# A change to a kernel

A Trainium2 kernel in raw Bass. Each change is traced through the code before it is run; then its result is given, and at the end why.

## The inputs

From the reference program:

~~~python
kernel_name = 'mk_gps_d1_gnn_r64_01d85c'
~~~

The reference program's inputs, by name, type and shape:

~~~text
x: float32 [50000, 256]
src: int32 [12500]
dst: int32 [12500]
edge_attr_64: float32 [12500, 64]
edge_weight: float32 [12500]
node_type_100: int32 [50000]
L0_gnn_embed_table: float32 [100, 256]
L0_gnn_W_dist: float32 [64, 256]
L0_gnn_b_dist: float32 [256]
L0_gnn_W_comb: float32 [512, 256]
L0_gnn_b_comb: float32 [256]
L0_mix_t: float32 [4]
L0_mix_w_qkv: float32 [256, 384]
L0_mix_mem_kv: float32 [2, 4, 32, 4]
L0_mix_w_out: float32 [128, 256]
L0_mix_b_out: float32 [256]
L0_mix_g_out: float32 [256]
L0_mix_g_pre: float32 [256]
L0_ffn_attention_mask: float32 [8, 1, 1, 64]
L0_ffn_wr: float32 [256, 1]
L0_ffn_br: float32 [1]
L0_ffn_w1: float32 [256, 1024]
L0_ffn_b1: float32 [1024]
L0_ffn_w2: float32 [1024, 256]
L0_ffn_b2: float32 [256]
~~~

## The kernel

This version passes the check below. Parts that the changes do not touch are left out, as marked.

~~~python
from contextlib import ExitStack
import numpy as np
import concourse.bass as bass
from concourse import mybir
F32 = mybir.dt.float32
BF16 = mybir.dt.bfloat16
I32 = mybir.dt.int32
ALU = mybir.AluOpType
ACT = mybir.ActivationFunctionType
AX = mybir.AxisListType
P = 128
J = 4
BLOCK = P * J
LN_EPS = 1e-5
RMS_FLOOR = 1e-12
CUTOFF = 5.0
FAR = float(1 << 20)
LOWEST = -3.0e38
class Step:
    def __init__(self, i, base):
        self.i, self.base = i, base
    def __add__(self, k):
        return Step(self.i, self.base + k)
    def __sub__(self, k):
        return Step(self.i, self.base - k)
    def of(self, scale, per):
        here = self.base // per * scale
        return here if self.i is None else self.i * (4 // per * scale) + here
    @property
    def n(self):
        return self.of(1, 1)
    def ring(self, k):
        return self.base % k
    def within(self, count):
        return self.i is not None or 0 <= self.base < count
    def is_last(self, count):
        return self.i is None and self.base == count - 1
def run_steps(eng, first, last, loop_from, loop_to, body):
    for n in range(first, loop_from):
        body(Step(None, n))
    with eng.Fori(0, (loop_to - loop_from) // 4) as i:
        for v in range(4):
            body(Step(i, loop_from + v))
    for n in range(loop_to, last + 1):
        body(Step(None, n))
def graph_layer(nc, a, out):
    x_d = a["x"]
    N, C = x_d.shape
    E = a["src"].shape[0]
    RBF = a["edge_attr_64"].shape[1]
    HID = a["L0_mix_w_out"].shape[0]
    HEADS = a["L0_mix_mem_kv"].shape[1]
    DH = HID // HEADS
    MEM = a["L0_mix_mem_kv"].shape[3]
    SPECIES = a["L0_gnn_embed_table"].shape[0]
    FF = a["L0_ffn_w1"].shape[1]
    NB = -(-N // BLOCK)
    COLS = NB * J
    TAIL = (N - (NB - 1) * BLOCK) // J
    NT = -(-E // P)
    assert C == 2 * P and HID == P and N % J == 0 and 0 < TAIL < P and NT == NB and NB % 2 == 0
    FULL_LANES, LAST_LANE = E // NT, E % NT
    K_SEL = N // 2 - 1
    NC = -(-K_SEL // BLOCK)
    LISTED = NC * J
    SLOTS = E + 1
    TABLE = -(-(SLOTS + P) // P) * P
    FK = FF // P
    REL = J + 1
    HI_LO = ((0, 0), (1, 0), (0, 1))
    ctx = ExitStack()
    with ctx:
        def sb(name, shape, dt=F32):
            return ctx.enter_context(nc.sbuf_tensor(name, shape, dt))
        def sem(name):
            return ctx.enter_context(nc.semaphore(name))
        ident = sb("ident", [P, P])
        ones = sb("ones", [P, P])
        ones_b = sb("ones_b", [P, P], BF16)
        bias_tmp = sb("bias_tmp", [P, C], BF16)
        before = sb("before", [P, P])
# ... lines 82 to 86 left out
        half_neg = sb("half_neg", [P, 16])
# ... lines 88 to 96 left out
        bias_b = sb("bias_b", [P, 3, C], BF16)
        b1_c = sb("b1_c", [P, FK])
        gout_r = sb("gout_r", [P, C])
        wr_r = sb("wr_r", [P, C])
# ... lines 101 to 104 left out
        g_f = sb("g_f", [P, C])
# ... lines 106 to 109 left out
        stat2 = sb("stat2", [P, COLS, 4])
# ... lines 111 to 113 left out
        AREA = 35000
        area = sb("area", [P, AREA])
        class Layout:
            def __init__(self):
                self.at = 0
            def __call__(self, *dims, dt=F32):
                size = int(np.prod(dims))
                words = size // 2 if dt == BF16 else size
                v = area[:, self.at:self.at + words]
                self.at += words
                assert self.at <= AREA, self.at
                if dt != F32:
                    v = v.bitcast(dt)
                names = " ".join(f"d{k}" for k in range(len(dims)))
                kw = {f"d{k}": dims[k] for k in range(len(dims))}
                return v.rearrange(f"p ({names}) -> p {names}", **kw) if len(dims) > 1 else v
        la = Layout()
        x_r = la(4, J, C)
# ... lines 132 to 188 left out
        lb = Layout()
        lb(4, J, C)
        xn = lb(2, J, C)
        s_b = lb(4, J, C)
        ag = lb(2, J, C)
        xs_b = lb(2, 2, 2, BLOCK, dt=BF16)
        q_e = lb(2, BLOCK)
        q_t = lb(2, BLOCK)
# ... lines 197 to 200 left out
        dot_junk = lb(J, C)
        sumsq = lb(4, J)
        mix_r = lb(4, 4, J)
        x1 = lb(2, J, C)
        o_b = lb(2, J, C)
        bn_b = lb(J, 6)
        ln_b = lb(2, 8, J)
        powb_in = lb(2, 2, J)
        powb_out = lb(2, 2, J)
# ... lines 210 to 244 left out
        slot_tab = nc.dram_tensor("slot_tab", [NB * BLOCK, 1], I32, kind="Internal").ap()
        agg_tab = nc.dram_tensor("agg_tab", [TABLE, C], F32, kind="Internal").ap()
        row_tab = nc.dram_tensor("row_tab", [NB * BLOCK, 4], F32, kind="Internal").ap()
        psum = [ctx.enter_context(nc.psum_tensor(f"bank{k}", [P, 512], F32)) for k in range(8)]
# ... lines 249 to 309 left out
        s_ready = sem("s_ready")
# ... lines 311 to 314 left out
        comb_ready = sem("comb_ready")
# ... lines 316 to 318 left out
        q_scaled = sem("q_scaled")
        qt_ps = sem("qt_ps")
        qt_ready = sem("qt_ready")
        mix_ready = sem("mix_ready")
        sumsq_ready = sem("sumsq_ready")
        powb_in_ready = sem("powb_in_ready")
        powb_ready = sem("powb_ready")
        factors_ready = sem("factors_ready")
        mix_used = sem("mix_used")
        u_ready = sem("u_ready")
        x1_ready = sem("x1_ready")
        ln_step = sem("ln_step")
        o_ready = sem("o_ready")
# ... lines 332 to 361 left out
        def wait(eng, s, value):
            if isinstance(value, int):
                if value > 0:
                    eng.wait_ge(s, value)
            else:
                if eng is nc.gpsimd:
                    eng.reg_mov(pool_count, value)
                    eng.wait_ge(constants_ready, 1)
                    eng.wait_ge(s, pool_count)
                else:
                    eng.wait_ge(s, value)
                    eng.wait_ge(constants_ready, 1)
        def rows_of(s, count=NB):
            return TAIL if s.is_last(count) else P
        def x_block(t, s):
            n = rows_of(s)
            rows = s.n * BLOCK
            return t[bass.ds(rows, n * J), :].rearrange("(p j) c -> p j c", j=J)
        LOOP_A = (4, 4 + (NB - 6 - 4) // 4 * 4)
        LOOP_B = (8, 8 + (NB - 4 - 8) // 4 * 4)
        LOOP_C = (4, 4 + (NC - 3 - 4) // 4 * 4)
        N_WEIGHTS = 21
        block = ctx.enter_context(nc.Block())
        @block.sync
        def _(sp):
            def load(dst, src, spread=False):
                sp.dma_start(dst, src, allow_slow_non_contiguous=spread).then_inc(weights_in, 16)
            sp.wait_ge(pool_init, 5)
            n_full = FULL_LANES * NT
            for k, name in enumerate(("dst", "src")):
                sp.dma_start(ends[0:FULL_LANES, k], a[name][0:n_full].rearrange("(p t) -> p t", t=NT)).then_inc(edges_in, 16)
                sp.dma_start(ends[FULL_LANES:FULL_LANES + 1, k, 0:LAST_LANE], a[name][n_full:E].rearrange("(p t) -> p t", p=1)).then_inc(edges_in, 16)
            sp.dma_start(cut[0:FULL_LANES, :], a["edge_weight"][0:n_full].rearrange("(p t) -> p t", t=NT)).then_inc(edges_in, 16)
            sp.dma_start(cut[FULL_LANES:FULL_LANES + 1, 0:LAST_LANE], a["edge_weight"][n_full:E].rearrange("(p t) -> p t", p=1)).then_inc(edges_in, 16)
            load(st_qkv, a["L0_mix_w_qkv"].rearrange("(k p) n -> p k n", p=P))
# ... lines 397 to 415 left out
            load(st_w2, a["L0_ffn_w2"].rearrange("(k p) n -> p k n", p=P))
            sp.dma_start(agg_tab.rearrange("(p r) c -> p r c", p=P), zero.unsqueeze(1).to_broadcast([P, TABLE // P, C])).then_inc(table_zeroed, 16)
            sp.wait_ge(slots_ready, 1)
            sp.dma_start(slot_tab.rearrange("(b p j) o -> p b (j o)", p=P, j=J), slot_i.rearrange("p (b j) -> p b j", j=J)).then_inc(slots_stored, 16)
            def load_a(s):
                if s.within(NB):
                    wait(sp, normed, (s - 3).n)
                    sp.dma_start(x_r[0:rows_of(s), s.ring(4)], x_block(x_d, s)).then_inc(x_in[s.ring(4)], 16)
            run_steps(sp, 0, NB - 1, *LOOP_A, load_a)
            sp.wait_ge(stage_a_done, 1)
            def traffic_b(s):
                ld, st = s + 3, s - 4
                if ld.within(NB):
                    wait(sp, u_ready, (ld - 3).n)
                    sp.dma_start(x_r[0:rows_of(ld), ld.ring(4)], x_block(x_d, ld)).then_inc(xb_in[ld.ring(4)], 16)
                if st.within(NB):
                    wait(sp, o_ready, (st + 1).n)
                    sp.dma_start(x_block(out, st), o_b[0:rows_of(st), st.ring(2)]).then_inc(o_stored[st.ring(2)], 16)
            run_steps(sp, -3, NB + 3, *LOOP_B, traffic_b)
            sp.wait_ge(params_ready, 1)
            sp.dma_start(row_tab.rearrange("(b p j) k -> p b (j k)", p=P, j=J), stat2[:].rearrange("p (b j) k -> p b (j k)", j=J)).then_inc(params_stored, 16)
        @block.gpsimd
        def _(pool):
# ... lines 439 to 461 left out
            def step_a(s):
# ... lines 463 to 478 left out
                if t.within(NT):
# ... lines 480 to 482 left out
                    g.indirect_dma_start(emb[:, k], None, a["L0_gnn_embed_table"],
                                         bass.IndirectOffsetOnAxis(ap=kind_c[:, k:k + 1], axis=0), bounds_check=SPECIES - 1, oob_is_err=False).then_inc(emb_in[k], 16)
                t = s - 2
                if t.within(NT):
# ... lines 487 to 491 left out
            pool.wait_ge(added, 16 * NT)
            pool.wait_ge(stage_a_done, 1)
            def step_b(s):
                t = s - 3
                if t.within(NB + 1):
                    k = t.ring(2)
                    wait(pool, powb_in_ready, t.n + 1)
                    g.tensor_tensor(powb_out[:, k], powb_in[:, k], half_neg[:, 0:2 * J].rearrange("p (a b) -> p a b", a=2), ALU.pow).then_inc(powb_ready, 1)
                t = s + 1
                if t.within(NB):
                    k = t.ring(2)
                    wait(pool, s_ready, (t - 1).n)
                    g.memset(ag[:, k], 0.0).then_inc(ag_zero, 1)
                    wait(pool, ag_zero, t.n + 1)
                    wait(pool, idx_ready, t.n + 1)
                    for j in range(J):
                        g.indirect_dma_start(ag[:, k, j], None, agg_tab, bass.IndirectOffsetOnAxis(ap=idx_b[:, k, j:j + 1], axis=0),
                                             bounds_check=TABLE - 1, oob_is_err=False).then_inc(ag_in[k], 16)
                if s.within(NB):
                    n, k = rows_of(s), s.ring(2)
                    wait(pool, xn_ready, s.n + 1)
                    wait(pool, ag_in[k], s.of(16 * J, 2) + 16 * J)
                    g.tensor_tensor(x_r[0:n, s.ring(4)], x_r[0:n, s.ring(4)], ag[0:n, k], ALU.add).then_inc(s_ready, 1)
                t = s - 1
                if t.within(NB):
                    n, k = rows_of(t), t.ring(2)
                    wait(pool, q_sums, 2 * t.n + 2)
                    wait(pool, q_exp, t.n + 1)
                    v = q_e[0:n, k].rearrange("p (h d) -> p h d", d=DH)
                    g.tensor_tensor(v, v, q_inv[0:n, k].unsqueeze(2).to_broadcast([n, 16, DH]), ALU.mult).then_inc(q_scaled, 1)
            run_steps(pool, -1, NB + 3, *LOOP_B, step_b)
            pool.wait_ge(params_stored, 16)
            for k in range(2):
                pool.wait_ge(o_stored[k], 16 * (NB // 2))
            def step_c(s):
                t = s + 2
                if t.within(NC):
                    k = t.ring(4)
                    wait(pool, cols_c, t.n + 1)
                    wait(pool, scattered[k], t.of(16 * J, 4))
                    for j in range(J):
                        g.indirect_dma_start(g_r[:, k, j], None, out, bass.IndirectOffsetOnAxis(ap=row_c[:, k, j:j + 1], axis=0),
                                             bounds_check=N - 1, oob_is_err=False).then_inc(rows_in[k], 16)
                        g.indirect_dma_start(par[:, k, j], None, row_tab, bass.IndirectOffsetOnAxis(ap=row_c[:, k, j:j + 1], axis=0),
                                             bounds_check=N - 1, oob_is_err=False).then_inc(pars_in[k], 16)
                t = s - 1
                if t.within(NC):
                    k = t.ring(4)
                    wait(pool, y_ready, t.n + 1)
                    for j in range(J):
                        g.indirect_dma_start(out, bass.IndirectOffsetOnAxis(ap=row_c[:, k, j:j + 1], axis=0), g_r[:, k, j], None,
                                             bounds_check=N - 1, oob_is_err=False).then_inc(scattered[k], 16)
# ... lines 544 to 547 left out
        def _(act):
# ... lines 549 to 551 left out
            def step_a(s):
# ... lines 553 to 572 left out
                if b.within(NB):
# ... lines 574 to 578 left out
                    sc.activation(e_t[:, b.ring(2), 0:w], psum[2][:, 0:w], ACT.Exp, bias=neg_max[:, k:k + 1], accum_out=row_sum[:, k:k + 1])
                    sc.activation(decay[:, k:k + 1], run_max[:, (k - 1) % 4:(k - 1) % 4 + 1], ACT.Exp, bias=neg_max[:, k:k + 1]).then_inc(exp_ready, 1)
                t = s - 1
                if t.within(NT):
                    wait(act, merged, t.n + 1)
                    sc.copy(msg_t[:, t.ring(2)], psum[6][:, 0:C]).then_inc(merged_t, 1)
                    wait(act, contrib_ps, t.n + 1)
                    wait(act, added, (t - 1).of(16, 1))
                    sc.copy(contrib[:, t.ring(2)], psum[6][:, C:2 * C]).then_inc(contrib_ready, 1)
            run_steps(act, 0, NB + 1, *LOOP_A, step_a)
            act.wait_ge(g_step, 2)
            sc.activation(mem_e, mem_k[:], ACT.Exp, bias=neg_max[:, (NB - 1) % 4:(NB - 1) % 4 + 1], accum_out=small[:, 8:9]).then_inc(g_act, 1)
            def step_b(s):
                b = s - 2
                if b.within(NB):
                    n = rows_of(b)
                    wait(act, qt_ps, b.n + 1)
                    wait(act, mix_ready, (b - 1).n)
                    sc.copy(q_t[:, b.ring(2)].rearrange("p (j r) -> p j r", j=J)[:, :, 0:n], psum[3][:].rearrange("p (j r) -> p j r", j=J)[:, :, 0:n]).then_inc(qt_ready, 1)
                if s.within(NB):
                    n = rows_of(s)
                    wait(act, xbt_ready, s.n + 1)
                    wait(act, comb_ready, (s - 1).n)
                    for k in range(2):
                        ins = sc.copy(xs_b[:, s.ring(2), 0, k].rearrange("p (j r) -> p j r", j=J)[:, :, 0:n],
                                      psum[k][:].rearrange("p (j r) -> p j r", j=J)[:, :, 0:n])
                    ins.then_inc(bhi_ready, 1)
                b = s + 1
                if b.within(NB):
                    n, k = rows_of(b), b.ring(2)
                    wait(act, xb_in[b.ring(4)], b.of(16, 4) + 16)
                    wait(act, xbt_ready, (b - 1).n)
                    for j in range(J):
                        col = b.n * J + j
                        ins = sc.activation(xn[0:n, k, j], x_r[0:n, b.ring(4), j], ACT.Identity, scale=inv_sd[0:n, bass.ds(col, 1)], bias=shift[0:n, bass.ds(col, 1)])
                    ins.then_inc(xn_ready, 1)
                b = s - 1
                if b.within(NB):
                    n, k = rows_of(b), b.ring(2)
                    wait(act, qmax_step, 2 * b.n + 2)
                    for j in range(J):
                        col = b.n * J + j
                        ins = sc.activation(q_e[0:n, k, j * P:(j + 1) * P], q_e[0:n, k, j * P:(j + 1) * P], ACT.Exp,
                                            scale=inv_rms[0:n, bass.ds(col, 1)])
                    ins.then_inc(q_exp, 1)
                b = s - 2
                if b.within(NB):
                    n = rows_of(b)
                    wait(act, mix_ready, b.n + 1)
                    for j in range(J):
                        ins = sc.activation(sq_junk[0:n, j], psum[6 + j // 2][0:n, j % 2 * C:(j % 2 + 1) * C], ACT.Square,
                                            accum_out=sumsq[0:n, b.ring(4), j:j + 1])
                    ins.then_inc(sumsq_ready, 1)
                b = s - 4
                if b.within(NB):
                    n, k = rows_of(b), b.ring(2)
                    wait(act, factors_ready, b.n + 1)
                    wait(act, o_stored[k], b.of(16, 2))
                    for j in range(J):
                        ins = sc.activation(o_b[0:n, k, j], x1[0:n, k, j], ACT.Identity, scale=mix_r[0:n, b.ring(4), 2, j:j + 1], bias=mix_r[0:n, b.ring(4), 3, j:j + 1])
                    ins.then_inc(o_ready, 1)
            run_steps(act, -1, NB + 3, *LOOP_B, step_b)
            def step_c(s):
                if s.within(NC):
                    for m in range(FK):
                        wait(act, h_ps, s.of(FK, 1) + m + 1)
                        wait(act, h_lo, s.of(FK, 1) + m - 3)
                        sc.activation(h_f[:, m % 4], psum[2 + m % 4][:], ACT.Gelu_apprx_tanh, bias=b1_c[:, m:m + 1]).then_inc(h_act, 1)
                b = s + 1
                if b.within(NC):
                    wait(act, ct_ready, b.n + 1)
                    wait(act, h_ps, (b - 1).of(FK, 1))
                    for k in range(2):
                        ins = sc.copy(xs_c[:, b.ring(2), 0, k], psum[k][:])
                    ins.then_inc(chi_ready, 1)
            run_steps(act, -1, NC - 1, *LOOP_C, step_c)
        @block.vector
        def _(dve):
            v = nc.vector
            def split(parts, whole, done=None):
                v.tensor_copy(parts[0], whole).then_inc(dve_init, 1)
                split.count += 1
                dve.wait_ge(dve_init, split.count)
                ins = v.tensor_tensor(parts[1], whole, parts[0], ALU.subtract)
                return ins
            split.count = 0
            def chain(ins):
                ins.then_inc(dve_init, 1)
                split.count += 1
                dve.wait_ge(dve_init, split.count)
# ... lines 669 to 706 left out
            def hot(t, k, used):
                if used is not None:
                    wait(dve, hot_used, used)
                v.tensor_scalar(hot_p[:, k], iota_c[:, 0:P], dst_p[:, bass.ds(t, 1)], None, ALU.is_equal)
                v.tensor_scalar(hot_c[:, k], iota_c[:, 0:COLS], dst_c[:, bass.ds(t, 1)], None, ALU.is_equal).then_inc(hot_ready, 1)
# ... lines 712 to 822 left out
                        def part(t):
                            return t.rearrange("p (j r) -> p j r", j=J)[:, :, 0:n]
# ... lines 825 to 885 left out
            dve.wait_ge(g_ps, 4)
            v.tensor_scalar(g_f[:], psum[3][:, 0:C], small[:, 4:5], None, ALU.mult).then_inc(g_ready, 1)
            dve.wait_ge(added, 16 * NT)
            v.tensor_copy(small[:, 5:6], small[:, 4:5]).then_inc(stage_a_done, 1)
            def step_b(s):
                b = s + 2
                if b.within(NB):
                    k = b.ring(2)
                    wait(dve, ag_in[k], b.of(16 * J, 2))
                    v.tensor_copy(idx_b[:, k], agg_row[:, bass.ds(b.n * J, J)]).then_inc(idx_ready, 1)
                b = s - 3
                if b.within(NB + 1):
                    if b.within(NB):
                        wait(dve, sumsq_ready, b.n + 1)
                    v.tensor_scalar(powb_in[:, b.ring(2), 0], sumsq[:, b.ring(4)], 1.0 / C, RMS_FLOOR ** 2 / C, ALU.mult, ALU.max).then_inc(powb_in_ready, 1)
                if s.within(NB):
                    n = rows_of(s)
                    wait(dve, xbt_ready, s.n + 1)
                    wait(dve, bhi_ready, s.n + 1)
                    def part(t):
                        return t.rearrange("p (j r) -> p j r", j=J)[:, :, 0:n]
# ... lines 907 to 910 left out
                if b.within(NB):
                    n, k = rows_of(b), b.ring(2)
                    wait(dve, q_ready, b.n + 1)
                    q4 = psum[2][0:n, :].rearrange("p (h d) -> p h d", d=DH)
                    v.tensor_reduce(q_max[0:n, k], q4, AX.X, ALU.max).then_inc(qmax_step, 1)
                    wait(dve, qmax_step, 2 * b.n + 1)
                    wait(dve, qt_ps, (b - 1).n)
                    v.tensor_tensor(q_e[0:n, k].rearrange("p (h d) -> p h d", d=DH), q4, q_max[0:n, k].unsqueeze(2).to_broadcast([n, 16, DH]), ALU.subtract).then_inc(qmax_step, 1)
                b = s - 4
                if b.within(NB):
                    k4, cols = b.ring(4), bass.ds(b.n * J, J)
                    mr, lb_, r = mix_r[:, k4], ln_b[:, b.ring(2)], powb_out[:, s.ring(2) ^ 1, 1]
                    wait(dve, powb_ready, b.n + 2)
                    v.tensor_scalar(mr[:, 2], r, 1.0, None, ALU.add)
                    v.scalar_tensor_tensor(mr[:, 3], lb_[:, 0], -0.5, r, ALU.mult, ALU.mult).then_inc(factors_ready, 1)
                    v.tensor_copy(stat2[:, cols, 1], r)
                b = s - 3
                if b.within(NB):
                    n, k4 = rows_of(b), b.ring(4)
                    wait(dve, powb_ready, b.n + 1)
                    wait(dve, o_ready, (b - 1).n)
                    for j in range(J):
                        ins = v.scalar_tensor_tensor(x1[0:n, b.ring(2), j], psum[6 + j // 2][0:n, j % 2 * C:(j % 2 + 1) * C], powb_out[0:n, b.ring(2), 0, j:j + 1], gout_r[0:n],
                                                     ALU.mult, ALU.mult)
                    ins.then_inc(mix_used, 1)
                b = s - 1
                if b.within(NB):
                    n, k = rows_of(b), b.ring(2)
                    wait(dve, q_exp, b.n + 1)
                    v.tensor_reduce(q_sum[0:n, k], q_e[0:n, k].rearrange("p (h d) -> p h d", d=DH), AX.X, ALU.add).then_inc(q_sums, 1)
                b = s - 3
                if b.within(NB):
                    n, k, k4 = rows_of(b), b.ring(2), b.ring(4)
                    wait(dve, mix_used, b.n + 1)
                    wait(dve, u_ready, b.n + 1)
                    v.tensor_tensor(x1[0:n, k], x1[0:n, k], s_b[0:n, k4], ALU.add).then_inc(x1_ready, 1)
                b = s - 1
                if b.within(NB):
                    n, k = rows_of(b), b.ring(2)
                    wait(dve, q_sums, 2 * b.n + 1)
                    v.reciprocal(q_inv[0:n, k], q_sum[0:n, k]).then_inc(q_sums, 1)
                    wait(dve, comb_ready, b.n + 1)
                    wait(dve, s_ready, b.n + 1)
                    for h in range(2):
                        sv = slice(2 * h, 2 * h + 2)
                        ins = v.tensor_tensor(s_b[0:n, b.ring(4), sv], psum[4 + h][0:n, :].rearrange("p (j c) -> p j c", j=2), x_r[0:n, b.ring(4), sv], ALU.add)
                    ins.then_inc(u_ready, 1)
                b = s - 3
                if b.within(NB):
                    n, k = rows_of(b), b.ring(2)
                    lb_ = ln_b[:, k]
                    wait(dve, x1_ready, b.n + 1)
                    for j in range(J):
                        v.bn_stats(bn_b[0:n, j], x1[0:n, k, j])
                        ins = v.tensor_tensor_reduce(dot_junk[0:n, j], x1[0:n, k, j], wr_r[0:n], 1.0, 0.0, ALU.mult, ALU.add, lb_[0:n, 6, j:j + 1])
                    at = b.of(4, 1)
                    ins.then_inc(ln_step, 1)
                    cols = bass.ds(b.n * J, J)
                    wait(dve, ln_step, at + 1)
                    v.tensor_tensor(lb_[:, 0], bn_b[:, :, 1], bn_b[:, :, 4], ALU.add)
                    v.tensor_tensor(lb_[:, 1], bn_b[:, :, 1], bn_b[:, :, 4], ALU.subtract)
                    v.tensor_tensor(lb_[:, 2], bn_b[:, :, 2], bn_b[:, :, 5], ALU.add).then_inc(ln_step, 1)
                    v.tensor_copy(dot2[:, cols], lb_[:, 6])
                    wait(dve, ln_step, at + 2)
                    v.scalar_tensor_tensor(lb_[:, 3], lb_[:, 1], 0.25, lb_[:, 1], ALU.mult, ALU.mult).then_inc(ln_step, 1)
                    v.tensor_scalar(stat2[:, cols, 0], lb_[:, 0], 0.5, None, ALU.mult)
                    v.tensor_scalar(lb_[:, 4], lb_[:, 2], 1.0 / C, LN_EPS, ALU.mult, ALU.add).then_inc(ln_step, 1)
                    wait(dve, ln_step, at + 4)
                    v.tensor_tensor(powb_in[:, b.ring(2) ^ 1, 1], lb_[:, 4], lb_[:, 3], ALU.add)
            v.memset(powb_in, 1.0)
            v.memset(sumsq, 1.0)
            v.memset(bn_b, 0.0)
            v.memset(ln_b, 0.0)
            chain(v.memset(mix_r, 1.0))
            run_steps(dve, -2, NB + 3, *LOOP_B, step_b)
            dve.wait_ge(factors_ready, NB)
            for k in range(2):
                dve.wait_ge(o_stored[k], 16 * (NB // 2))
# ... lines 989 to 1059 left out
            PER = 512 // (3 * REL)
# ... lines 1061 to 1084 left out
            def step_c(s):
                b = s + 1
                if s.within(NC):
                    k = s.ring(2)
                    wait(dve, y_ps, (s - 1).of(2, 1))
                    for m in range(FK):
                        wait(dve, h_act, s.of(FK, 1) + m + 1)
                        v.tensor_copy(h_s[:, k, 0, m], h_f[:, m % 4]).then_inc(h_hi, 1)
                        wait(dve, h_hi, s.of(FK, 1) + m + 1)
                        v.tensor_tensor(h_s[:, k, 1, m], h_f[:, m % 4], h_s[:, k, 0, m], ALU.subtract).then_inc(h_lo, 1)
                        if m == FK // 2 - 1 and b.within(NC):
                            normalise_c(b)
                        if m == FK - 3 and (s + 2).within(NC):
                            columns_c(s + 2)
                else:
                    if (s + 2).within(NC):
                        columns_c(s + 2)
                    if b.within(NC):
                        normalise_c(b)
                if b.within(NC):
                    wait(dve, ct_ready, b.n + 1)
                    wait(dve, chi_ready, b.n + 1)
                    for h in range(2):
                        ins = v.tensor_tensor(xs_c[:, b.ring(2), 1, h], psum[h][:], xs_c[:, b.ring(2), 0, h], ALU.subtract)
                    ins.then_inc(clo_ready, 1)
                b = s - 1
                if b.within(NC):
                    for h in range(2):
                        finish_c(b, h)
            def columns_c(b):
                k = b.ring(4)
                wait(dve, scattered[k], b.of(16 * J, 4))
                v.tensor_copy(row_c[:, k], list_keep[:, bass.ds(b.n * J, J)]).then_inc(cols_c, 1)
            def normalise_c(b):
                k4, k = b.ring(4), b.ring(2)
                wait(dve, rows_in[k4], b.of(16 * J, 4) + 16 * J)
                wait(dve, pars_in[k4], b.of(16 * J, 4) + 16 * J)
                wait(dve, ct_ready, (b - 1).n)
                for j in range(J):
                    ins = v.tensor_scalar(ln_c[:, k, j], g_r[:, k4, j], par[:, k4, j, 0:1], par[:, k4, j, 1:2], ALU.subtract, ALU.mult)
                ins.then_inc(ln_ready, 1)
            def finish_c(b, h):
                k4 = b.ring(4)
                wait(dve, y_ps, b.of(2, 1) + h + 1)
                for j in (2 * h, 2 * h + 1):
                    row = g_r[:, k4, j]
                    ins = v.scalar_tensor_tensor(row, psum[6 + h][:, j % 2 * C:(j % 2 + 1) * C], par[:, k4, j, 2:3], row, ALU.mult, ALU.add)
                ins.then_inc(y_ready if h else y_half, 1)
            run_steps(dve, -2, NC, *LOOP_C, step_c)
        @block.tensor
        def _(pe):
            t_ = nc.tensor
            def mm(o, lhs, rhs, first, last):
                return t_.matmul(o, lhs, rhs, start=first, stop=last)
            def three(o, lhs, rhs, more=(), open_=True, close=True):
                n = 0
                todo = [(x, y, k) for k in range(2) for x, y in HI_LO]
                for x, y, k in todo:
                    ins = mm(o, lhs(x, k), rhs(y, k), open_ and n == 0, close and n == len(todo) - 1)
                    n += 1
                return ins
            def rank_totals(mask_sums, turn):
                pe.wait_ge(rank_in, turn)
                mm(psum[4][:, 0:NB], before[:], mask_sums, True, True)
                mm(psum[5][:, 0:NB], ones[:], mask_sums, True, True).then_inc(rank_sums, 1)
            pe.wait_ge(constants_ready, 3)
            def count_tile(k, ready, first, last):
                wait(pe, hot_ready, ready)
                ins = mm(psum[7][:, 0:COLS], hot_p[:, k], hot_c[:, k], first, last)
                ins.then_inc(counted if last else hot_used, 1)
# ... lines 1155 to 1229 left out
            t_.transpose(psum[1][0:MEM, 0:P], mem_e, ident[:])
            t_.transpose(psum[1][0:MEM, P:2 * P], mem_v[:], ident[:]).then_inc(g_ps, 1)
            pe.wait_ge(g_step, 3)
            for k in range(2):
                mm(psum[2][:, 0:P], wv_f[:, k], acc_t[:, k], k == 0, False)
            mm(psum[2][:, 0:P], mem_t[0:MEM, 1], mem_t[0:MEM, 0], False, True).then_inc(g_ps, 1)
            pe.wait_ge(g_step, 7)
            pe.wait_ge(en_ready, NB)
            mm(psum[3][:, 0:C], ctx_t, wo_f[:], True, True).then_inc(g_ps, 1)
            pe.wait_ge(stage_a_done, 1)
            def step_b(s):
                b = s - 2
                if b.within(NB):
                    n = rows_of(b)
                    wait(pe, q_scaled, b.n + 1)
                    wait(pe, qt_ready, b.n)
                    for j in range(J):
                        ins = t_.transpose(psum[3][:, j * P:j * P + n], q_e[0:n, b.ring(2), j * P:(j + 1) * P], ident[0:n, 0:n])
                    ins.then_inc(qt_ps, 1)
                if s.within(NB):
                    n = rows_of(s)
                    wait(pe, xn_ready, s.n + 1)
                    wait(pe, blo_ready, s.n)
                    for k in range(2):
                        for j in range(J):
                            ins = t_.transpose(psum[k][:, j * P:j * P + n], xn[0:n, s.ring(2), j, k * P:(k + 1) * P], ident[0:n, 0:n])
                    ins.then_inc(xbt_ready, 1)
                b = s - 1
                if b.within(NB):
                    n, kk = rows_of(b), b.ring(2)
                    wait(pe, bhi_ready, b.n + 1)
                    wait(pe, blo_ready, b.n + 1)
                    wait(pe, qmax_step, b.of(2, 1))
                    for j in range(J):
                        ins = three(psum[2][0:n, j * P:(j + 1) * P], lambda x, k: xs_b[:, kk, x, k, j * P:j * P + n], lambda y, k: wq_s[:, y, k])
                    ins.then_inc(q_ready, 1)
                    wait(pe, u_ready, b.n)
                    for j in range(J):
                        o = psum[4 + j // 2][0:n, j % 2 * C:(j % 2 + 1) * C]
                        three(o, lambda x, k: xs_b[:, kk, x, k, j * P:j * P + n], lambda y, k: wc_s[:, y, k], close=False)
                        ins = mm(o, ones_b[:, 0:n], bias_b[:, 0], False, True)
                    ins.then_inc(comb_ready, 1)
                b = s - 2
                if b.within(NB):
                    n = rows_of(b)
                    wait(pe, qt_ready, b.n + 1)
                    wait(pe, mix_used, b.n)
                    for j in range(J):
                        o = psum[6 + j // 2][0:n, j % 2 * C:(j % 2 + 1) * C]
                        mm(o, q_t[:, b.ring(2), j * P:j * P + n], g_f[:], True, False)
                        ins = mm(o, ones_b[:, 0:n], bias_b[:, 1], False, True)
                    ins.then_inc(mix_ready, 1)
            run_steps(pe, 0, NB + 1, *LOOP_B, step_b)
            pe.wait_ge(t_counts, 1)
            mm(psum[0][:, 0:1], ones[:], small[:, 16:17], True, True).then_inc(t_total, 1)
            with pe.Fori(0, 31) as i:
                wait(pe, t_counts, i + 2)
                mm(psum[0][:, 0:1], ones[:], small[:, 16:17], True, True).then_inc(t_total, 1)
            pe.wait_ge(t_counts, 33)
            mm(psum[0][:, 0:1], ones[:], small[:, 16:17], True, True).then_inc(t_total, 1)
            rank_totals(t_rk[:, 0], 2)
            rank_totals(t_rk[:, 0], 3)
            PER = 512 // (3 * REL)
# ... lines 1293 to 1307 left out
            def step_c(s):
                if s.within(NC):
                    kk = s.ring(2)
                    wait(pe, chi_ready, s.n + 1)
                    wait(pe, clo_ready, s.n + 1)
                    for m in range(FK):
                        wait(pe, h_act, s.of(FK, 1) + m - 3)
                        three(psum[2 + m % 4][:], lambda x, k: w1_s[:, x, k, m * P:(m + 1) * P], lambda y, k: xs_c[:, kk, y, k]).then_inc(h_ps, 1)
                b = s + 1
                if b.within(NC):
                    wait(pe, ln_ready, b.n + 1)
                    wait(pe, clo_ready, b.n)
                    for k in range(2):
                        for j in range(J):
                            ins = t_.transpose(psum[k][:, j * P:(j + 1) * P], ln_c[:, b.ring(2), j, k * P:(k + 1) * P], ident[:])
                    ins.then_inc(ct_ready, 1)
                b = s - 1
                if b.within(NC):
                    kk = b.ring(2)
                    wait(pe, h_lo, b.of(FK, 1) + FK)
                    for h in range(2):
                        wait(pe, y_half if h == 0 else y_ready, b.n)
                        for j in (2 * h, 2 * h + 1):
                            o = psum[6 + h][:, j % 2 * C:(j % 2 + 1) * C]
                            for m in range(FK):
                                for x, y in HI_LO:
                                    mm(o, h_s[:, kk, x, m, j * P:(j + 1) * P], w2_s[:, y, m], m == 0 and (x, y) == (0, 0), False)
                            ins = mm(o, ones_b[:], bias_b[:, 2], False, True)
                        ins.then_inc(y_ps, 1)
            run_steps(pe, -1, NC, *LOOP_C, step_c)
NAMES = ["x", "src", "dst", "edge_attr_64", "edge_weight", "node_type_100", "L0_gnn_embed_table", "L0_gnn_W_dist", "L0_gnn_b_dist", "L0_gnn_W_comb",
         "L0_gnn_b_comb", "L0_mix_w_qkv", "L0_mix_mem_kv", "L0_mix_w_out", "L0_mix_b_out", "L0_mix_g_out", "L0_mix_g_pre", "L0_ffn_wr", "L0_ffn_br",
         "L0_ffn_w1", "L0_ffn_b1", "L0_ffn_w2", "L0_ffn_b2"]
def kernel(**inputs):
    import concourse.bacc as bacc
    from concourse.bass_utils import run_bass_kernel_spmd
    nc = bacc.Bacc("TRN2", target_bir_lowering=False, num_devices=1)
    arrays, args = {}, {}
    for name in NAMES:
        v = np.ascontiguousarray(inputs[name])
        arrays[f"in_{name}"] = v
        args[name] = nc.dram_tensor(f"in_{name}", v.shape, mybir.dt.from_np(v.dtype), kind="ExternalInput").ap()
    out = nc.dram_tensor("layer_out", inputs["x"].shape, F32, kind="ExternalOutput").ap()
    graph_layer(nc, args, out)
    return run_bass_kernel_spmd(nc, [arrays], core_ids=[0]).results[0]["layer_out"]
~~~

## The check

Each version is built for the chip and then run in the instruction-level simulator with its race detector on. The run must end, and the outputs must be finite and agree with the reference within bounds. A version can fail by a data race, a semaphore race, a deadlock, NaN or inf, wrong values, a read of memory that it has not written, or a refusal by the build. The simulator fills memory that was never written with NaN and refuses most reads of bytes that still belong to an earlier tile. The race detector takes semaphore waits and drains, with what follows from them, as order. Queue order serves between TensorE's matmuls and transposes, except in the row-tile case below; on another engine it does not order a compute instruction's write after an earlier compute instruction's read, whatever the distance. It also counts as data races, when nothing orders them, two engines on one PSUM bank and 32-partition quadrant, reads included; two matmuls from different row tiles of one tiling mode into one bank and quadrant; and two Pool instructions in which different Q7 cores both read or both write the same 16 partitions, the cores being counted from each operand's start partition. A wait on an engine's compute instruction covers its earlier compute instructions. Most reads of SBUF or PSUM bytes last written under another tensor's name are refused, padding included.

## Change 1, to the kernel above

~~~diff
--- before.py
+++ after.py
@@ -201,7 +201,7 @@
         dot_junk = lb(J, C)
         sumsq = lb(4, J)
         mix_r = lb(4, 4, J)
-        x1 = lb(2, J, C)
+        x1 = lb(4, J, C)
         o_b = lb(2, J, C)
         bn_b = lb(J, 6)
         ln_b = lb(2, 8, J)
@@ -379,6 +379,7 @@
             return t[bass.ds(rows, n * J), :].rearrange("(p j) c -> p j c", j=J)
         LOOP_A = (4, 4 + (NB - 6 - 4) // 4 * 4)
         LOOP_B = (8, 8 + (NB - 4 - 8) // 4 * 4)
+        LAST_B = NB + 5
         LOOP_C = (4, 4 + (NC - 3 - 4) // 4 * 4)
         N_WEIGHTS = 21
         block = ctx.enter_context(nc.Block())
@@ -424,14 +425,14 @@
             run_steps(sp, 0, NB - 1, *LOOP_A, load_a)
             sp.wait_ge(stage_a_done, 1)
             def traffic_b(s):
-                ld, st = s + 3, s - 4
+                ld, st = s + 3, s - 6
                 if ld.within(NB):
                     wait(sp, u_ready, (ld - 3).n)
                     sp.dma_start(x_r[0:rows_of(ld), ld.ring(4)], x_block(x_d, ld)).then_inc(xb_in[ld.ring(4)], 16)
                 if st.within(NB):
                     wait(sp, o_ready, (st + 1).n)
                     sp.dma_start(x_block(out, st), o_b[0:rows_of(st), st.ring(2)]).then_inc(o_stored[st.ring(2)], 16)
-            run_steps(sp, -3, NB + 3, *LOOP_B, traffic_b)
+            run_steps(sp, -3, LAST_B, *LOOP_B, traffic_b)
             sp.wait_ge(params_ready, 1)
             sp.dma_start(row_tab.rearrange("(b p j) k -> p b (j k)", p=P, j=J), stat2[:].rearrange("p (b j) k -> p b (j k)", j=J)).then_inc(params_stored, 16)
         @block.gpsimd
@@ -492,11 +493,6 @@
             pool.wait_ge(added, 16 * NT)
             pool.wait_ge(stage_a_done, 1)
             def step_b(s):
-                t = s - 3
-                if t.within(NB + 1):
-                    k = t.ring(2)
-                    wait(pool, powb_in_ready, t.n + 1)
-                    g.tensor_tensor(powb_out[:, k], powb_in[:, k], half_neg[:, 0:2 * J].rearrange("p (a b) -> p a b", a=2), ALU.pow).then_inc(powb_ready, 1)
                 t = s + 1
                 if t.within(NB):
                     k = t.ring(2)
@@ -519,7 +515,12 @@
                     wait(pool, q_exp, t.n + 1)
                     v = q_e[0:n, k].rearrange("p (h d) -> p h d", d=DH)
                     g.tensor_tensor(v, v, q_inv[0:n, k].unsqueeze(2).to_broadcast([n, 16, DH]), ALU.mult).then_inc(q_scaled, 1)
-            run_steps(pool, -1, NB + 3, *LOOP_B, step_b)
+                t = s - 3
+                if t.within(NB + 2):
+                    k = (t + 1).ring(2)
+                    wait(pool, powb_in_ready, t.n + 1)
+                    g.tensor_tensor(powb_out[:, k], powb_in[:, k], half_neg[:, 0:2 * J].rearrange("p (a b) -> p a b", a=2), ALU.pow).then_inc(powb_ready, 1)
+            run_steps(pool, -1, LAST_B, *LOOP_B, step_b)
             pool.wait_ge(params_stored, 16)
             for k in range(2):
                 pool.wait_ge(o_stored[k], 16 * (NB // 2))
@@ -589,7 +590,7 @@
             act.wait_ge(g_step, 2)
             sc.activation(mem_e, mem_k[:], ACT.Exp, bias=neg_max[:, (NB - 1) % 4:(NB - 1) % 4 + 1], accum_out=small[:, 8:9]).then_inc(g_act, 1)
             def step_b(s):
-                b = s - 2
+                b = s - 3
                 if b.within(NB):
                     n = rows_of(b)
                     wait(act, qt_ps, b.n + 1)
@@ -621,7 +622,7 @@
                         ins = sc.activation(q_e[0:n, k, j * P:(j + 1) * P], q_e[0:n, k, j * P:(j + 1) * P], ACT.Exp,
                                             scale=inv_rms[0:n, bass.ds(col, 1)])
                     ins.then_inc(q_exp, 1)
-                b = s - 2
+                b = s - 3
                 if b.within(NB):
                     n = rows_of(b)
                     wait(act, mix_ready, b.n + 1)
@@ -629,15 +630,15 @@
                         ins = sc.activation(sq_junk[0:n, j], psum[6 + j // 2][0:n, j % 2 * C:(j % 2 + 1) * C], ACT.Square,
                                             accum_out=sumsq[0:n, b.ring(4), j:j + 1])
                     ins.then_inc(sumsq_ready, 1)
-                b = s - 4
+                b = s - 6
                 if b.within(NB):
                     n, k = rows_of(b), b.ring(2)
                     wait(act, factors_ready, b.n + 1)
                     wait(act, o_stored[k], b.of(16, 2))
                     for j in range(J):
-                        ins = sc.activation(o_b[0:n, k, j], x1[0:n, k, j], ACT.Identity, scale=mix_r[0:n, b.ring(4), 2, j:j + 1], bias=mix_r[0:n, b.ring(4), 3, j:j + 1])
+                        ins = sc.activation(o_b[0:n, k, j], x1[0:n, b.ring(4), j], ACT.Identity, scale=mix_r[0:n, b.ring(4), 2, j:j + 1], bias=mix_r[0:n, b.ring(4), 3, j:j + 1])
                     ins.then_inc(o_ready, 1)
-            run_steps(act, -1, NB + 3, *LOOP_B, step_b)
+            run_steps(act, -1, LAST_B, *LOOP_B, step_b)
             def step_c(s):
                 if s.within(NC):
                     for m in range(FK):
@@ -893,11 +894,32 @@
                     k = b.ring(2)
                     wait(dve, ag_in[k], b.of(16 * J, 2))
                     v.tensor_copy(idx_b[:, k], agg_row[:, bass.ds(b.n * J, J)]).then_inc(idx_ready, 1)
-                b = s - 3
-                if b.within(NB + 1):
-                    if b.within(NB):
-                        wait(dve, sumsq_ready, b.n + 1)
-                    v.tensor_scalar(powb_in[:, b.ring(2), 0], sumsq[:, b.ring(4)], 1.0 / C, RMS_FLOOR ** 2 / C, ALU.mult, ALU.max).then_inc(powb_in_ready, 1)
+                b = s - 2
+                if b.within(NB):
+                    n = rows_of(b)
+                    wait(dve, comb_ready, b.n + 1)
+                    wait(dve, s_ready, b.n + 1)
+                    for h in range(2):
+                        sv = slice(2 * h, 2 * h + 2)
+                        ins = v.tensor_tensor(s_b[0:n, b.ring(4), sv], psum[4 + h][0:n, :].rearrange("p (j c) -> p j c", j=2), x_r[0:n, b.ring(4), sv], ALU.add)
+                    ins.then_inc(u_ready, 1)
+                b = s - 4
+                if b.within(NB):
+                    n = rows_of(b)
+                    wait(dve, powb_ready, b.n + 1)
+                    wait(dve, o_ready, (b - 3).n)
+                    for j in range(J):
+                        ins = v.scalar_tensor_tensor(x1[0:n, b.ring(4), j], psum[6 + j // 2][0:n, j % 2 * C:(j % 2 + 1) * C], powb_out[0:n, (b + 1).ring(2), 0, j:j + 1],
+                                                     gout_r[0:n], ALU.mult, ALU.mult)
+                    ins.then_inc(mix_used, 1)
+                b = s - 6
+                if b.within(NB):
+                    cols = bass.ds(b.n * J, J)
+                    mr, means, rr = mix_r[:, b.ring(4)], ln_b[:, b.ring(2), 0], powb_out[:, (b + 1).ring(2), 1]
+                    wait(dve, powb_ready, b.n + 3)
+                    v.tensor_scalar(mr[:, 2], rr, 1.0, None, ALU.add)
+                    v.scalar_tensor_tensor(mr[:, 3], means, -0.5, rr, ALU.mult, ALU.mult).then_inc(factors_ready, 1)
+                    v.tensor_copy(stat2[:, cols, 1], rr)
                 if s.within(NB):
                     n = rows_of(s)
                     wait(dve, xbt_ready, s.n + 1)
@@ -918,71 +940,50 @@
                     v.tensor_tensor(q_e[0:n, k].rearrange("p (h d) -> p h d", d=DH), q4, q_max[0:n, k].unsqueeze(2).to_broadcast([n, 16, DH]), ALU.subtract).then_inc(qmax_step, 1)
                 b = s - 4
                 if b.within(NB):
-                    k4, cols = b.ring(4), bass.ds(b.n * J, J)
-                    mr, lb_, r = mix_r[:, k4], ln_b[:, b.ring(2)], powb_out[:, s.ring(2) ^ 1, 1]
-                    wait(dve, powb_ready, b.n + 2)
-                    v.tensor_scalar(mr[:, 2], r, 1.0, None, ALU.add)
-                    v.scalar_tensor_tensor(mr[:, 3], lb_[:, 0], -0.5, r, ALU.mult, ALU.mult).then_inc(factors_ready, 1)
-                    v.tensor_copy(stat2[:, cols, 1], r)
-                b = s - 3
-                if b.within(NB):
-                    n, k4 = rows_of(b), b.ring(4)
-                    wait(dve, powb_ready, b.n + 1)
-                    wait(dve, o_ready, (b - 1).n)
-                    for j in range(J):
-                        ins = v.scalar_tensor_tensor(x1[0:n, b.ring(2), j], psum[6 + j // 2][0:n, j % 2 * C:(j % 2 + 1) * C], powb_out[0:n, b.ring(2), 0, j:j + 1], gout_r[0:n],
-                                                     ALU.mult, ALU.mult)
-                    ins.then_inc(mix_used, 1)
+                    n = rows_of(b)
+                    wait(dve, mix_used, b.n + 1)
+                    v.tensor_tensor(x1[0:n, b.ring(4)], x1[0:n, b.ring(4)], s_b[0:n, b.ring(4)], ALU.add).then_inc(x1_ready, 1)
                 b = s - 1
                 if b.within(NB):
                     n, k = rows_of(b), b.ring(2)
                     wait(dve, q_exp, b.n + 1)
                     v.tensor_reduce(q_sum[0:n, k], q_e[0:n, k].rearrange("p (h d) -> p h d", d=DH), AX.X, ALU.add).then_inc(q_sums, 1)
-                b = s - 3
-                if b.within(NB):
-                    n, k, k4 = rows_of(b), b.ring(2), b.ring(4)
-                    wait(dve, mix_used, b.n + 1)
-                    wait(dve, u_ready, b.n + 1)
-                    v.tensor_tensor(x1[0:n, k], x1[0:n, k], s_b[0:n, k4], ALU.add).then_inc(x1_ready, 1)
-                b = s - 1
-                if b.within(NB):
-                    n, k = rows_of(b), b.ring(2)
                     wait(dve, q_sums, 2 * b.n + 1)
                     v.reciprocal(q_inv[0:n, k], q_sum[0:n, k]).then_inc(q_sums, 1)
-                    wait(dve, comb_ready, b.n + 1)
-                    wait(dve, s_ready, b.n + 1)
-                    for h in range(2):
-                        sv = slice(2 * h, 2 * h + 2)
-                        ins = v.tensor_tensor(s_b[0:n, b.ring(4), sv], psum[4 + h][0:n, :].rearrange("p (j c) -> p j c", j=2), x_r[0:n, b.ring(4), sv], ALU.add)
-                    ins.then_inc(u_ready, 1)
+                b = s - 4
+                if b.within(NB):
+                    wait(dve, x1_ready, b.n + 1)
+                    moments(b, (0, 1))
                 b = s - 3
-                if b.within(NB):
-                    n, k = rows_of(b), b.ring(2)
-                    lb_ = ln_b[:, k]
-                    wait(dve, x1_ready, b.n + 1)
-                    for j in range(J):
-                        v.bn_stats(bn_b[0:n, j], x1[0:n, k, j])
-                        ins = v.tensor_tensor_reduce(dot_junk[0:n, j], x1[0:n, k, j], wr_r[0:n], 1.0, 0.0, ALU.mult, ALU.add, lb_[0:n, 6, j:j + 1])
-                    at = b.of(4, 1)
-                    ins.then_inc(ln_step, 1)
-                    cols = bass.ds(b.n * J, J)
+                if b.within(NB + 2):
+                    if b.within(NB):
+                        wait(dve, sumsq_ready, b.n + 1)
+                    v.tensor_scalar(powb_in[:, s.ring(2), 0], sumsq[:, b.ring(4)], 1.0 / C, RMS_FLOOR ** 2 / C, ALU.mult, ALU.max).then_inc(powb_in_ready, 1)
+                b = s - 4
+                if b.within(NB):
+                    lb_, cols, at = ln_b[:, b.ring(2)], bass.ds(b.n * J, J), b.of(4, 1)
+                    moments(b, (2, 3)).then_inc(ln_step, 1)
                     wait(dve, ln_step, at + 1)
                     v.tensor_tensor(lb_[:, 0], bn_b[:, :, 1], bn_b[:, :, 4], ALU.add)
                     v.tensor_tensor(lb_[:, 1], bn_b[:, :, 1], bn_b[:, :, 4], ALU.subtract)
                     v.tensor_tensor(lb_[:, 2], bn_b[:, :, 2], bn_b[:, :, 5], ALU.add).then_inc(ln_step, 1)
                     v.tensor_copy(dot2[:, cols], lb_[:, 6])
                     wait(dve, ln_step, at + 2)
-                    v.scalar_tensor_tensor(lb_[:, 3], lb_[:, 1], 0.25, lb_[:, 1], ALU.mult, ALU.mult).then_inc(ln_step, 1)
+                    v.scalar_tensor_tensor(lb_[:, 3], lb_[:, 1], 0.25, lb_[:, 1], ALU.mult, ALU.mult)
+                    v.tensor_scalar(lb_[:, 4], lb_[:, 2], 1.0 / C, LN_EPS, ALU.mult, ALU.add).then_inc(ln_step, 1)
                     v.tensor_scalar(stat2[:, cols, 0], lb_[:, 0], 0.5, None, ALU.mult)
-                    v.tensor_scalar(lb_[:, 4], lb_[:, 2], 1.0 / C, LN_EPS, ALU.mult, ALU.add).then_inc(ln_step, 1)
-                    wait(dve, ln_step, at + 4)
-                    v.tensor_tensor(powb_in[:, b.ring(2) ^ 1, 1], lb_[:, 4], lb_[:, 3], ALU.add)
-            v.memset(powb_in, 1.0)
-            v.memset(sumsq, 1.0)
+                    wait(dve, ln_step, at + 3)
+                    v.tensor_tensor(powb_in[:, (s + 1).ring(2), 1], lb_[:, 4], lb_[:, 3], ALU.add).then_inc(ln_step, 1)
+            def moments(b, js):
+                n = rows_of(b)
+                for j in js:
+                    v.bn_stats(bn_b[0:n, j], x1[0:n, b.ring(4), j])
+                    ins = v.tensor_tensor_reduce(dot_junk[0:n, j], x1[0:n, b.ring(4), j], wr_r[0:n], 1.0, 0.0, ALU.mult, ALU.add, ln_b[0:n, b.ring(2), 6, j:j + 1])
+                return ins
             v.memset(bn_b, 0.0)
             v.memset(ln_b, 0.0)
             chain(v.memset(mix_r, 1.0))
-            run_steps(dve, -2, NB + 3, *LOOP_B, step_b)
+            run_steps(dve, -2, LAST_B, *LOOP_B, step_b)
             dve.wait_ge(factors_ready, NB)
             for k in range(2):
                 dve.wait_ge(o_stored[k], 16 * (NB // 2))
@@ -1238,14 +1239,6 @@
             mm(psum[3][:, 0:C], ctx_t, wo_f[:], True, True).then_inc(g_ps, 1)
             pe.wait_ge(stage_a_done, 1)
             def step_b(s):
-                b = s - 2
-                if b.within(NB):
-                    n = rows_of(b)
-                    wait(pe, q_scaled, b.n + 1)
-                    wait(pe, qt_ready, b.n)
-                    for j in range(J):
-                        ins = t_.transpose(psum[3][:, j * P:j * P + n], q_e[0:n, b.ring(2), j * P:(j + 1) * P], ident[0:n, 0:n])
-                    ins.then_inc(qt_ps, 1)
                 if s.within(NB):
                     n = rows_of(s)
                     wait(pe, xn_ready, s.n + 1)
@@ -1263,6 +1256,19 @@
                     for j in range(J):
                         ins = three(psum[2][0:n, j * P:(j + 1) * P], lambda x, k: xs_b[:, kk, x, k, j * P:j * P + n], lambda y, k: wq_s[:, y, k])
                     ins.then_inc(q_ready, 1)
+                b = s - 3
+                if b.within(NB):
+                    n = rows_of(b)
+                    wait(pe, qt_ready, b.n + 1)
+                    wait(pe, mix_used, b.n)
+                    for j in range(J):
+                        o = psum[6 + j // 2][0:n, j % 2 * C:(j % 2 + 1) * C]
+                        mm(o, q_t[:, b.ring(2), j * P:j * P + n], g_f[:], True, False)
+                        ins = mm(o, ones_b[:, 0:n], bias_b[:, 1], False, True)
+                    ins.then_inc(mix_ready, 1)
+                b = s - 1
+                if b.within(NB):
+                    n, kk = rows_of(b), b.ring(2)
                     wait(pe, u_ready, b.n)
                     for j in range(J):
                         o = psum[4 + j // 2][0:n, j % 2 * C:(j % 2 + 1) * C]
@@ -1272,14 +1278,12 @@
                 b = s - 2
                 if b.within(NB):
                     n = rows_of(b)
-                    wait(pe, qt_ready, b.n + 1)
-                    wait(pe, mix_used, b.n)
-                    for j in range(J):
-                        o = psum[6 + j // 2][0:n, j % 2 * C:(j % 2 + 1) * C]
-                        mm(o, q_t[:, b.ring(2), j * P:j * P + n], g_f[:], True, False)
-                        ins = mm(o, ones_b[:, 0:n], bias_b[:, 1], False, True)
-                    ins.then_inc(mix_ready, 1)
-            run_steps(pe, 0, NB + 1, *LOOP_B, step_b)
+                    wait(pe, q_scaled, b.n + 1)
+                    wait(pe, qt_ready, b.n)
+                    for j in range(J):
+                        ins = t_.transpose(psum[3][:, j * P:j * P + n], q_e[0:n, b.ring(2), j * P:(j + 1) * P], ident[0:n, 0:n])
+                    ins.then_inc(qt_ps, 1)
+            run_steps(pe, 0, NB + 2, *LOOP_B, step_b)
             pe.wait_ge(t_counts, 1)
             mm(psum[0][:, 0:1], ones[:], small[:, 16:17], True, True).then_inc(t_total, 1)
             with pe.Fori(0, 31) as i:
~~~

### Trace

1. Hunks in order.
- `x1` grows from ring 2 to ring 4, moving `o_b`, `bn_b`, `ln_b`, `powb_in` and `powb_out` up by 2048 words of `area`.
- `LAST_B = NB + 5` is added, and sync stores trail by 6.
- Pool's pow moves to the end of its step, runs for NB+2 trips and uses slot `(t + 1).ring(2)`.
- ACT: the `q_t` copy and squares go to s-3, the output to s-6, reading the `x1` ring of 4.
- DVE: u goes to s-2, x1 to s-4, factors to s-6, moments are split, and the memsets of `powb_in` and `sumsq` are removed.
- PE: mix goes to s-3 before comb, the q transposes go last, and the run ends at NB+2.

2. Space. `x1` adds 2048 words. The visible `lb` items up to `powb_out` total about 23.8k words, against AREA 35000. The few unseen items would have to be very large to trip the assert. That is not a concern.

3. Does the `x1` ring survive? Block b is written at DVE step b+4 after `wait(dve, o_ready, (b - 3).n)`. That count means ACT has finished block b-4, the slot's last reader. For b=4 the wait is 1, so block 0 is out. ACT reads after `factors_ready`, incremented by a DVE instruction later than the add. Both directions are held.

4. Removed wait `u_ready, b.n + 1` before the add. `s_b` of block b is written at step b+2 and read at b+4. The add follows `wait(dve, mix_used, b.n + 1)`, and mix_used comes from a later DVE instruction, so it covers u. For the slot's reuse, u of block b at step b+2 comes after the `x1_ready` wait for block b-4 at step b. Closed.

5. `ln_step`: per block the increments are moments (1), `lb_[:, 2]` (2), `lb_[:, 4]` (3), `powb_in` (4), so `at = 4b` fits the waits at+1, at+2, at+3. `means` of block b is read at step b+6, and the same `ln_b` slot is rewritten later in that step for b+2. The wait on `x1_ready`, incremented by a DVE instruction after the factors, stands between. `bn_b` reads are covered by the at+2 wait before the next block's stats.

6. Pow slots. At DVE step s the first half goes to `powb_in[:, s.ring(2), 0]`; the second half for the next step goes to `(s + 1).ring(2)`. Pow t belongs to s=t+3 and takes k=(t+1)%2=s%2. A variance of block b, written at step b+4, is used by pow t=b+2, and the factors wait for b+3 and read slot (b+1)%2. That agrees. Reuse: the first half written at s was last read by pow s-5, and `powb_ready >= s-3` was waited for. At s=NB+4 the factor wait for block NB-2 asks NB+1, and at NB+5 it asks NB+2, which the NB+2 pows reach. Pow t overwrites `powb_out` after DVE step t+3, while its old readers sit at step t+2. All ordered.

7. Deadlock? Take step s=10. DVE u(8) needs comb 9 from PE step 9; x1(6) needs pow 6, issued by Pool at step 9; factors(4) need the same pow. PE's q(9) precedes mix(7), which needs `mix_used` 7, the x1(6) just issued, and `qt_ready` 8 from the first item of ACT's step 10, fed by PE's last item of step 9. ACT squares(7) follow, then DVE's `sumsq_ready` 8. PE comb(9) needs u 9 from DVE step 10. Sync's load of block 11 is at its step 8 and needs u 8, from DVE step 9. The chain always goes back. At the end, PE step NB+2 does mix NB-1, and ACT and sync step NB+5 do block NB-1. Nothing waits on itself.

8. PSUM banks 6 and 7: PE waits `mix_used`, ACT waits `mix_ready`, and DVE reads only after the pow, which follows `sumsq_ready`. Banks 4 and 5: PE waits `u_ready`, DVE waits `comb_ready`. Bank 3: `qt_ready` and `qt_ps`. Each pair of engines is kept apart per bank, as the Trainium skill's PSUM page demands.

9. Is the dropped `v.memset(sumsq, 1.0)` needed? Slots 0 to 3 are first filled by blocks 0 to 3 with all 128 rows; a tail block leaves older finite rows. For b=NB and NB+1 the DVE reads slots of blocks NB-4 and NB-3, already written. Not needed.

10. Is the dropped `v.memset(powb_in, 1.0)` needed? The pow reads `powb_in[:, k]`, both halves. Pow t=0 (s=3) reads slot 1. Slot 1 first half: DVE step 3. Slot 1 second half: it would come from step 2, where b=s-4=-2, outside NB; its first writer is step 4. Pow t=1 (s=4) reads slot 0, whose second half would come from step 3, b=-1; its first writer is step 5. So the first two pows read four words per partition in each slot that stage B has not written. Nothing printed writes them under this view, and no added line replaces the memset.

11. What do those bytes hold? `area` is one tensor, so stage A data may lie there, or nothing. The stage A layout is left out in part, so that cannot be told. If unwritten, the simulator supplies NaN; if stale, a negative number to the power -0.5 gives NaN and zero gives inf. Only positive leftovers give a finite result. Order is not the trouble: Pool waits on `stage_a_done`.

12. Does the result reach an output? The factors of block 0 wait for `powb_ready` 3, the product of pow t=2, whose second half is the variance of block 0. So the bad halves of pows 0 and 1 are overwritten unused; x1 uses only half 0. NaN stays in `powb_out`, on the way.

13. Weighing. Semaphores, rings and banks close. The remaining fault is the first two pows taking uninitialised second halves. It is met at Pool step 3 on every schedule; a refusal of an unwritten read is the neighbouring form. The forecast is NaN or inf on the way. A pass remains possible if the leftovers are positive or unused lanes are tolerated.

Verdict before the run: it produces NaN or inf (chance of passing: 30 in 100).

### Result

The version passed the check.

## Why change 1 passed

A near version failed with a data race:

~~~text
RaceCondition: Single-core race (core 0)
WRITE(area) without proper synchronization with prior op READ(area) which is Pool instruction #503, but this WRITE is only synchronized with Pool instructions through #495.
Prior Instruction I-850 :  PL TensorTensor wait:S[powb_in_ready]>=2 out=[dt.float32@area_set+24864:[[35000, 128], [1, 8]]] in=[dt.float32@area_set+24848:[[35000, 128], [1, 8]], dt.float32@half_neg_set:[[16, 128], [1, 8]]] op=AluOpType.pow  update:S[powb_ready]++1
[cut]
~~~

From that version to this one:

~~~diff
--- before.py
+++ after.py
@@ -518,5 +518,5 @@
                 t = s - 3
                 if t.within(NB + 2):
-                    k = t.ring(2)
+                    k = (t + 1).ring(2)
                     wait(pool, powb_in_ready, t.n + 1)
                     g.tensor_tensor(powb_out[:, k], powb_in[:, k], half_neg[:, 0:2 * J].rearrange("p (a b) -> p a b", a=2), ALU.pow).then_inc(powb_ready, 1)
~~~

The easiest place to break was the slot that the pow uses. At step s the DVE writes the first half to `powb_in[:, s.ring(2), 0]`, then the variance to `powb_in[:, (s + 1).ring(2), 1]`. With t = s - 3, `k = (t + 1).ring(2)` equals `s.ring(2)`, so the pow never reads the slot that the same step's variance goes to. That slot's last reader is pow s - 4, covered by `wait(dve, powb_ready, b.n + 1)` with b = s - 4.

The near version had `k = t.ring(2)`. The message's pow waits for `powb_in_ready` 2, so t = 1 and s = 4, and it reads slot 1. DVE step 4 has waited only for `powb_ready` 1 (pow 0), then writes the variance of block 0 into slot 1. That is likely the unnamed write. The rule is in the message: a write must be synchronised with the earlier read. In the kernel before the change, `b.ring(2) ^ 1` with b = s - 3 kept that write off slot `t.ring(2)`.

The second halves that pows 0 and 1 read without the memset reach no output: `wait(dve, powb_ready, b.n + 3)` makes block 0 take pow 2.

On a chip. No chip run of this version is shown, and a pass in the simulator leaves that open.

The trace in hindsight. Step 13 went wrong: "The remaining fault is the first two pows taking uninitialised second halves. It is met at Pool step 3 on every schedule". Step 11 had said that the bytes "cannot be told", so nothing certain followed. `area` is one tensor reused by both layouts, so stage A data under the same name could lie there, and step 12 had already shown that the results are never read. The printed check asks for finite outputs. The run shows that the read was accepted; likely those bytes had been written, but no printed line shows it.

Step 6 settled the slot agreement correctly, yet argued reuse only for the first half ("last read by pow s-5"). The tight case is the second half, written to the slot of pow s - 4; the same count, `powb_ready` at least s - 3, just covers it. The near version broke there, and the trace did not name it as the riskiest place. Step 12 closed with "NaN stays in `powb_out`", which was unsupported: step 11 could not tell what the bytes held, and pows 2 and 3 overwrite both slots. The other recounted steps hold.

To carry over. When a producer fills the two halves of a ring slot in different steps, compute for each half the consumer's slot in the same step and the last reader that a wait covers. When a memset is dropped, follow whether the bytes it set have been written before they are read, since a read of unwritten memory is itself a failure, and only then whether the unset values reach an output.
